# A change to a kernel

A Trainium2 kernel in Tile. Each change is traced through the code before it is run; then its result is given, and at the end why.

## The inputs

From the reference program:

~~~python
kernel_name = 'mk_adaln_ffn_d1_seqx_r4_50c2d7'
_drawn_inputs = setup_inputs
def setup_inputs(seed: int=0):
    np.random.seed(seed)
    _w = jnp.asarray
    def _rec_inputs():
        import jax
        import jax.numpy as jnp
        _rk = jax.random.key(seed)
        x = -1.394e-06 + 0.9999 * jax.random.normal(jax.random.fold_in(_rk, 1), (16, 256, 512), jnp.float32)
        _lenS = 256 - jax.random.randint(jax.random.fold_in(_rk, 7), (16,), 0, max(1, 256 // 4) + 1, jnp.int32)
        _lenS2 = 256 - jax.random.randint(jax.random.fold_in(_rk, 8), (16,), 0, max(1, 256 // 4) + 1, jnp.int32)
        cond_2048 = -0.00499425 + 1.0058 * jax.random.normal(jax.random.fold_in(_rk, 11), (16, 512), jnp.float32)
        return (x, cond_2048)
    x, cond_2048 = _rec_inputs()
    def _L0_cond_setup():
        import jax, jax.numpy as jnp
        import numpy as np
        B, T, D = (16, 128, 512)
        key = jax.random.key(seed)
        k0, k1, k2, k3 = jax.random.split(key, 4)
        scale = 1.0 / np.sqrt(D)
        return {'initial_state': jax.random.normal(k0, (B, D), jnp.float32), 'inputs': jax.random.normal(k1, (B, T, D), jnp.float32), 'W_ih': jax.random.normal(k2, (D, 3 * D), jnp.float32) * scale, 'W_hh': jax.random.normal(k3, (D, 3 * D), jnp.float32) * scale, 'b_ih': jnp.zeros((3 * D,), jnp.float32), 'b_hh': jnp.zeros((3 * D,), jnp.float32)}
    _L0_cond_all = _L0_cond_setup()
    _L0_cond_in = {k: v for k, v in _L0_cond_all.items() if k in ('W_ih', 'W_hh', 'b_ih', 'b_hh')}
    del _L0_cond_all
    def _L0_ffn_setup():
        import jax, jax.numpy as jnp
        import numpy as np
        NUM_EXPERTS = 16
        C = 1.0
        key = jax.random.key(seed)
        k1, k2, k3 = jax.random.split(key, 3)
        b, s, h = (4, 512, 512)
        return {'x': jax.random.normal(k1, (b, s, h), dtype=jnp.float32), 'router_w': jax.random.normal(k2, (h, NUM_EXPERTS), dtype=jnp.float32) * 0.02, 'router_b': jnp.zeros((NUM_EXPERTS,), dtype=jnp.float32), 'expert_w': jax.random.normal(k3, (h, h), dtype=jnp.float32) * 0.02, 'expert_b': jnp.zeros((h,), dtype=jnp.float32)}
    _L0_ffn_all = _L0_ffn_setup()
    _L0_ffn_in = {k: v for k, v in _L0_ffn_all.items() if k in ('router_w', 'router_b', 'expert_w', 'expert_b')}
    del _L0_ffn_all
    return {'x': x, 'cond_2048': cond_2048, 'L0_cond_W_ih': _L0_cond_in['W_ih'], 'L0_cond_W_hh': _L0_cond_in['W_hh'], 'L0_cond_b_ih': _L0_cond_in['b_ih'], 'L0_cond_b_hh': _L0_cond_in['b_hh'], 'L0_ffn_router_w': _L0_ffn_in['router_w'], 'L0_ffn_router_b': _L0_ffn_in['router_b'], 'L0_ffn_expert_w': _L0_ffn_in['expert_w'], 'L0_ffn_expert_b': _L0_ffn_in['expert_b']}
def setup_inputs(seed=0):
    import zlib
    import numpy as np
    out = dict(_drawn_inputs(seed))
    spreads = {'L0_cond_b_ih': (0.0, 0.8),
     'L0_cond_b_hh': (0.0, 0.8),
     'L0_ffn_router_b': (0.0, 0.8),
     'L0_ffn_expert_b': (0.0, 0.718)}
    factors = {'cond_2048': 8.0, 'L0_cond_W_hh': 4.561, 'L0_ffn_router_w': 3.627}
    for name, (base, spread) in spreads.items():
        noise = np.random.default_rng([zlib.crc32(name.encode()), seed]).standard_normal(out[name].shape)
        drawn = base * np.exp(spread * noise) if base else spread * noise
        out[name] = jnp.asarray(drawn.astype(out[name].dtype))
    for name, factor in factors.items():
        out[name] = (out[name] * factor).astype(out[name].dtype)
    return out
~~~

## The kernel

This version passes the check below.

~~~python
from contextlib import ExitStack
import concourse.bass as bass
import concourse.tile as tile
from concourse import mybir
from concourse.masks import make_identity
from concourse._compat import with_exitstack
F32 = mybir.dt.float32
BF16 = mybir.dt.bfloat16
F16 = mybir.dt.float16
I32 = mybir.dt.int32
AF = mybir.ActivationFunctionType
ALU = mybir.AluOpType
AX = mybir.AxisListType
@with_exitstack
def kernel_body(
    ctx: ExitStack,
    tc: tile.TileContext,
    x: bass.AP,
    cond: bass.AP,
    w_ih: bass.AP,
    w_hh: bass.AP,
    b_ih: bass.AP,
    b_hh: bass.AP,
    router_w: bass.AP,
    router_b: bass.AP,
    expert_w: bass.AP,
    expert_b: bass.AP,
    out: bass.AP,
):
    nc = tc.nc
    B, T, D = x.shape
    E = router_w.shape[1]
    P = 128
    QD = 32
    KC = D // P
    TG = P // B
    NG = T // TG
    TOPK = min(B * T // E, B * T)
    const = ctx.enter_context(tc.tile_pool(name="const", bufs=1))
    xs = const.tile([P, NG, D], F32, name="xs")
    ht = const.tile([P, NG, KC, P], F32, name="ht")
    HD = D // 2
    ewr = const.tile([P, KC, E + D], F32, name="ewr")
    rb = const.tile([P, E], F32, name="rb")
    lg = const.tile([P, E, NG], F32, name="lg")
    eb = const.tile([P, D], F32, name="eb")
    tot = const.tile([P, NG], F32, name="tot")
    QG = NG * E // P
    GH = P // E
    ident = const.tile([P, P], F32, name="ident")
    same_f = const.tile([P, P], F32, name="same_f")
    same_h = const.tile([P, P], F16, name="same_h")
    before_f = const.tile([P, P], F32, name="before_f")
    row_of = const.tile([P, GH], F32, name="row_of")
    ones_b = const.tile([P, B], F32, name="ones_b")
    zero = const.tile([P, QD], BF16, name="zero")
    nc.gpsimd.memset(zero, 0.0)
    def make_masks():
        make_identity(nc, ident)
        nc.gpsimd.memset(ones_b, 1.0)
        shift = GH.bit_length() - 1
        at = xs[:, NG - 7, 0:3].bitcast(I32)
        nc.gpsimd.iota(at[:, 0:1], pattern=[[0, 1]], base=0, channel_multiplier=1)
        nc.vector.tensor_single_scalar(at[:, 1:2], at[:, 0:1], shift, ALU.logical_shift_right)
        nc.vector.tensor_single_scalar(at[:, 2:3], at[:, 0:1], GH - 1, ALU.bitwise_and)
        at_f = xs[:, NG - 8, 0:3]
        nc.vector.tensor_copy(at_f, at)
        to_i = xs[:, NG - 9, 0 : 2 * P].bitcast(I32).rearrange("p (o e h) -> p o e h", o=2, h=GH)
        nc.gpsimd.iota(to_i[:, 0, :, :], pattern=[[1, E], [0, GH]], base=0, channel_multiplier=0)
        nc.gpsimd.iota(to_i[:, 1, :, :], pattern=[[0, E], [1, GH]], base=0, channel_multiplier=0)
        to = xs[:, NG - 10, 0 : 2 * P].rearrange("p (o n) -> p o n", o=2)
        nc.vector.tensor_copy(to, to_i.rearrange("p o e h -> p o (e h)"))
        nc.vector.tensor_scalar(same_f, to[:, 0, :], at_f[:, 1:2], None, ALU.is_equal)
        nc.vector.tensor_copy(same_h, same_f)
        nc.vector.tensor_scalar(before_f, to[:, 1, :], at_f[:, 2:3], None, ALU.is_gt)
        nc.vector.tensor_tensor(before_f, before_f, same_f, ALU.mult)
        nc.vector.tensor_scalar(row_of, to[:, 1, 0:GH], at_f[:, 2:3], None, ALU.is_equal)
    def begin_sums(bank):
        n = bank.shape[-1]
        for j in range(KC):
            nc.tensor.matmul(
                bank[QD * j : QD * (j + 1)],
                zero,
                zero[:, 0:E].unsqueeze(1).to_broadcast([P, n // E, E]),
                start=True,
                stop=True,
                tile_position=(0, QD * j),
            )
    late_groups = [g for g in range(NG) if g % 2 or g == NG - 2]
    def wide(g):
        return ht[:, g, :, :].rearrange("p k d -> p (k d)")
    ps_m = ctx.enter_context(tc.tile_pool(name="ps_m", bufs=2, space=bass.MemoryType.PSUM))
    def late_part(g, pe, part):
        k, h = divmod(part, 2)
        cols = slice(HD * h, HD * (h + 1))
        for j in range(KC):
            q = slice(QD * j, QD * (j + 1))
            nc.tensor.matmul(
                pe[q, cols],
                ht[:, g, k, q],
                ewr[:, k, E:][:, cols],
                start=False,
                stop=(k == KC - 1),
                tile_position=(0, QD * j),
                skip_group_check=True,
            )
    late = []
    late_sums = {}
    late_done = []
    gated = []
    def late_begin(pool, fresh=True):
        g = late_groups[len(late_done) + len(late)]
        pe = pool.tile([P, D], F32, name="pe", tag="pe")
        if fresh:
            begin_sums(pe)
        nc.scalar.copy(pe, eb)
        late.append((g, pe))
    def late_parts():
        for i, g in enumerate(late_groups):
            _, pe = late[0]
            for part in range(2 * KC):
                late_part(g, pe, part)
                if part == KC and i + 2 < len(late_groups):
                    n = (i + 2) % 5
                    late_begin(ps_m if n < 2 else late_pool[0], fresh=i < 3)
                if part == 2 * KC - 1:
                    late.pop(0)
                    late_done.append(g)
                    if gated:
                        late_sums[g] = pe
                    else:
                        nc.scalar.copy(wide(g), pe)
                yield
    late_pool = []
    parts = late_parts()
    def expert_for(n):
        for _ in range(n):
            next(parts, None)
    with (
        tc.tile_pool(name="wts", bufs=1) as wts,
        tc.tile_pool(name="xa", bufs=1) as xap,
        tc.tile_pool(name="xT", bufs=2) as xtp,
        tc.tile_pool(name="gates", bufs=1) as gp,
        tc.tile_pool(name="states", bufs=1) as sp,
        tc.tile_pool(name="ps_g", bufs=1, space=bass.MemoryType.PSUM) as ps_g,
    ):
        hs = sp.tile([P, KC, 2 * TG + 1, B], F32, name="hs")
        def slot(s):
            return 1 + (s - 1) % (2 * TG) if s else 0
        wih = wts.tile([P, KC, 3, D], F32, name="wih")
        whh = wts.tile([P, KC, 3, D], F32, name="whh")
        bias = wts.tile([P, 3, P], F32, name="bias")
        nb = wts.tile([P, P + E], F32, name="nb")
        b_raw = xs[0:2, NG - 4 : NG - 1, :]
        b_n = xs[0:1, NG - 1, :]
        b_r = xs[0:1, NG - 6, 0:E]
        c0 = xs[:, NG - 5, 0:P]
        ones = wts.tile([2, QD], F32, name="ones")
        nc.vector.memset(ones, 1.0)
        ra = [ps_g.tile([P, 2, P], F32, name=f"ra{i}") for i in range(2)]
        hn = [ps_g.tile([P, P + E], F32, name=f"hn{i}") for i in range(2)]
        zz = [ps_g.tile([P, P], F32, name=f"zz{i}") for i in range(2)]
        def quadrant(j, m=QD):
            return slice(QD * j, QD * j + m)
        def columns(ap, j):
            return ap.rearrange("p (c j i) -> p j c i", j=KC, i=QD)[:, j]
        def load_rows(dst, src, form):
            rows = src.rearrange(form, c=KC)
            for h in range(2):
                ks = slice(KC // 2 * h, KC // 2 * (h + 1))
                queues[h].dma_start(out=dst[:, ks, :], in_=rows[:, ks, :])
        xT = {}
        def load_xa(g, xa, j, qs):
            for o in range(2):
                q = QD * j + B * o
                qs[o].dma_start(
                    out=xa[q : q + B],
                    in_=x[:, g * TG + o : (g + 1) * TG : 2, j * P : (j + 1) * P],
                )
        def load_x(g, j, s):
            cols = slice(j * P, (j + 1) * P)
            nc.gpsimd.tensor_copy(xs[0:1, g, cols][:, 0:1], hs[0:1, 0, slot(s), 0:1])
            nc.sync.dma_start(out=xs[:, g, cols], in_=x[:, g * TG : (g + 1) * TG, cols])
        def new_xa():
            return xap.tile([P, TG // 2, P], F32, name="xa")
        def turn_x(g, xa, pairs=slice(0, TG // 2)):
            if g not in xT:
                xT[g] = xtp.tile([P, TG // 2, P], F32, name="xt")
            nc.vector.transpose(
                xT[g][:, pairs, :].rearrange("p q (c r) -> p q c r", c=KC),
                xa[:, pairs, :].rearrange("p q (i c) -> p q c i", c=KC),
            )
        queues = (nc.sync, nc.scalar)
        ET = mybir.EngineType
        xa0 = new_xa()
        xa1 = new_xa()
        with tc.manual_schedule(engines={ET.SP, ET.Activation, ET.Pool}):
            def load_pair(p, qs):
                for j in range(KC):
                    qs[j % 2].dma_start(
                        out=xa0[quadrant(j), p, :],
                        in_=x[:, 2 * p : 2 * p + 2, j * P : (j + 1) * P].rearrange("b o d -> o b d"),
                    )
            for i, gate in enumerate((0, 2, 1)):
                load_rows(wih[:, :, i, :], w_ih[:, gate * D : (gate + 1) * D], "(p c) n -> p c n")
            for gate in (0, 2, 1):
                load_rows(whh[:, :, gate, :], w_hh[:, gate * D : (gate + 1) * D], "(c p) n -> p c n")
            load_pair(0, (nc.gpsimd, nc.gpsimd))
            for dst, src in (
                (b_raw[0:1], b_ih.rearrange("(o g d) -> o g d", o=1, d=D)),
                (b_raw[1:2], b_hh.rearrange("(o g d) -> o g d", o=1, d=D)),
                (b_n, b_hh[2 * D :].rearrange("(o d) -> o d", o=1)),
                (b_r, router_b.rearrange("(o e) -> o e", o=1)),
            ):
                nc.gpsimd.dma_start(out=dst, in_=src)
            nc.gpsimd.memset(c0, 0.0)
            for j in range(KC):
                nc.gpsimd.dma_start(
                    out=c0[QD * j : QD * j + B, :].rearrange("b (c i) -> b c i", c=KC), in_=columns(cond, j)
                )
            load_pair(1, (nc.gpsimd, nc.gpsimd))
            for p in range(2, TG // 2):
                load_pair(p, (nc.sync, nc.sync))
            for j in range(KC):
                load_xa(1, xa1, j, (nc.sync, nc.sync))
            nc.sync.dma_start(out=ewr[:, :, E:], in_=expert_w.rearrange("(c p) n -> p c n", c=KC))
            nc.sync.dma_start(out=ewr[:, :, 0:E], in_=router_w.rearrange("(c p) n -> p c n", c=KC))
            nc.sync.dma_start(out=eb, in_=expert_b.rearrange("(o d) -> o d", o=1).to_broadcast([P, D]))
            nc.sync.dma_start(out=rb, in_=router_b.rearrange("(o e) -> o e", o=1).to_broadcast([P, E]))
        def biases(i):
            for dst, rows in (
                (ra[i][:, 0, :], b_raw[:, 0, :]),
                (ra[i][:, 1, :], b_raw[0:1, 2, :]),
                (hn[i][:, 0:P], b_n),
                (hn[i][:, P:], b_r),
                (zz[i], b_raw[:, 1, :]),
            ):
                for j in range(KC):
                    nc.tensor.matmul(
                        dst[quadrant(j)],
                        ones[0 : rows.shape[0]],
                        columns(rows, j) if rows.shape[-1] == D else rows,
                        start=False,
                        stop=True,
                        tile_position=(0, QD * j),
                        skip_group_check=True,
                    )
        turned = gp.tile([P, P], F32, name="nT")
        def of_step(ap, odd):
            return ap.rearrange("p (c q b) -> p c q b", q=2, b=B)[:, :, odd, :]
        def gather(g):
            n = TG - 1 if g == NG - 1 else TG
            at = slot(g * TG + 1)
            for k in range(KC):
                nc.gpsimd.tensor_copy(
                    ht[:, g, k, :].rearrange("p (b t) -> p b t", t=TG)[:, :, 0:n],
                    hs[:, k, at : at + n, :].rearrange("p t b -> p b t"),
                )
        def less_max(g, l):
            mx = gp.tile([P, 1], F32, name="mx")
            nc.vector.tensor_reduce(mx, l, AX.X, ALU.max)
            nc.vector.tensor_scalar(lg[:, :, g], l, mx, None, ALU.subtract)
        def logits(g, pl):
            for k in range(KC):
                for j in range(KC):
                    nc.tensor.matmul(
                        pl[quadrant(j)],
                        ht[:, g, k, quadrant(j)],
                        ewr[:, k, 0:E],
                        start=False,
                        stop=(k == KC - 1),
                        tile_position=(0, QD * j),
                        skip_group_check=True,
                    )
        pes = {}
        def expert(g, unit):
            quarter, k = divmod(unit, KC)
            if unit == 0:
                pes[g] = [ps_m.tile([P, D], F32, name="pe", tag="pe")[:, 0:n] for n in (E + HD, HD)]
            pe = pes[g][quarter // 2]
            w = pe.shape[-1] // 2
            at = w * (quarter % 2)
            src = at + (E + HD) * (quarter // 2)
            for j in range(KC):
                nc.tensor.matmul(
                    pe[quadrant(j), at : at + w],
                    ht[:, g, k, quadrant(j)],
                    ewr[:, k, src : src + w],
                    start=(k == 0),
                    stop=(k == KC - 1),
                    tile_position=(0, QD * j),
                )
        def expert_done(g):
            l = gp.tile([P, E], F32, name="l")
            nc.vector.tensor_tensor(l, pes[g][0][:, 0:E], rb, ALU.add)
            less_max(g, l)
            for h, pe in enumerate(pes[g]):
                d = slice(HD * h, HD * (h + 1))
                nc.vector.tensor_tensor(wide(g)[:, d], pe if h else pe[:, E:], eb[:, d], ALU.add)
        def preset(p):
            nc.scalar.copy(ra[p % 2], bias[:, 0:2, :])
            nc.scalar.copy(hn[p % 2], nb)
            nc.scalar.copy(zz[p % 2], bias[:, 2, :])
        def x_part(p, k, z):
            g, pair = divmod(p, TG // 2)
            lhs = xT[g][:, pair, QD * k : QD * (k + 1)]
            for j in range(KC):
                q = quadrant(j)
                dst, rhs = (
                    (zz[p % 2][q], columns(wih[:, k, 2, :], j))
                    if z
                    else (ra[p % 2][q], columns(wih[:, k, 0:2, :].rearrange("p g d -> p (g d)"), j))
                )
                nc.tensor.matmul(
                    dst, lhs, rhs, start=False, stop=(k == KC - 1), tile_position=(0, QD * j), skip_group_check=True
                )
        def h_part(s, gate, ks):
            p, odd = divmod(s, 2)
            m = QD if odd else B
            dst, gate_ = {"r": (ra[p % 2][:, 0, :], 0), "z": (zz[p % 2], 1), "n": (hn[p % 2][:, 0:P], 2)}[gate]
            for k in ks:
                lhs = hs[:, k, slot(s) - odd : slot(s) + 1, :].rearrange("p t b -> p (t b)")
                for j in range(KC):
                    nc.tensor.matmul(
                        dst[quadrant(j, m)],
                        lhs,
                        columns(whh[:, k, gate_, :], j),
                        start=False,
                        stop=(k == KC - 1),
                        tile_position=(0, QD * j),
                        skip_group_check=True,
                    )
        idle = ps_m.tile([P, D], F32, name="idle", tag="pe")
        def keep_clock(n):
            for _ in range(n):
                begin_sums(idle)
        with tc.manual_schedule(engines={ET.PE, ET.DVE}):
            for i in range(2):
                for bank in (ra[i].rearrange("p g d -> p (g d)"), hn[i], zz[i]):
                    begin_sums(bank)
            keep_clock(16)
            turn_x(0, xa0, slice(0, 1))
            for z in (False, True):
                for k in range(KC):
                    x_part(0, k, z)
            keep_clock(2)
            biases(1)
            biases(0)
            keep_clock(2)
            nc.vector.tensor_copy(bias[:, 0:2, :], ra[1])
            nc.vector.tensor_copy(nb, hn[1])
            nc.vector.tensor_copy(bias[:, 2, :], zz[1])
            turn_x(0, xa0, slice(1, 2))
            for z in (False, True):
                for k in range(KC):
                    x_part(1, k, z)
            nc.vector.transpose(turned, c0)
            nc.vector.tensor_copy(hs[:, :, 0, :], of_step(turned, 0))
        make_masks()
        xa_next = xa1
        first, second = range(KC // 2), range(KC // 2, KC)
        def deferred(g):
            return g in late_groups
        with tc.manual_schedule(engines={ET.PE, ET.Activation, ET.DVE, ET.Pool, ET.SP}):
            units = []
            for s in range(T):
                p, odd = divmod(s, 2)
                g, c = divmod(s, TG)
                for ks in (first, second):
                    h_part(s, "r", ks)
                    h_part(s, "n", ks)
                h_part(s, "z", range(KC))
                if g and c == 0:
                    gather(g - 1)
                    if not deferred(g - 1):
                        units = [(g - 1, unit) for unit in range(16)]
                apart = g and c < 2 and deferred(g - 1)
                if 2 <= s < T - 2:
                    n_ra = 2 if apart else 3
                    for k in range(n_ra, KC) if odd else range(n_ra):
                        x_part(p + 1, k, False)
                    if odd:
                        for k in range(KC):
                            x_part(p + 1, k, True)
                if apart and c == 0:
                    logits(g - 1, hn[(p + 1) % 2][:, P:])
                elif not apart:
                    for _ in range(2 if c == TG - 2 else 1):
                        if units:
                            expert(*units.pop(0))
                r = gp.tile([P, P], F32, name="r")
                nc.scalar.activation(r, ra[p % 2][:, 0, :], AF.Sigmoid)
                halves = [
                    (half, slice(QD * ks[0], QD * (ks[-1] + 1)), slice(ks[0], ks[-1] + 1))
                    for half, ks in enumerate((first, second))
                ]
                t, n, nT, zT = (
                    [gp.tile([P, P // 2], F32, name=f"{name}{half}") for half in range(2)]
                    for name in ("t", "n", "nT", "zT")
                )
                u, v = (
                    [gp.tile([P, KC // 2, B], F32, name=f"{name}{half}") for half in range(2)]
                    for name in ("u", "v")
                )
                zs = gp.tile([P, P], F32, name="zs")
                for half, cols, ks in halves:
                    nc.vector.tensor_tensor(t[half], r[:, cols], hn[p % 2][:, cols], ALU.mult)
                for half, cols, ks in halves:
                    nc.vector.tensor_tensor(t[half], t[half], ra[p % 2][:, 1, cols], ALU.add)
                for half, cols, ks in halves:
                    nc.scalar.activation(n[half], t[half], AF.Tanh)
                nc.scalar.activation(zs, zz[p % 2], AF.Sigmoid)
                def turn_n(half):
                    nc.vector.transpose(nT[half], n[half])
                def turn_z(half):
                    nc.vector.transpose(zT[half], zs[:, halves[half][1]])
                def less_n(half):
                    nc.vector.tensor_tensor(
                        u[half], hs[:, halves[half][2], slot(s), :], of_step(nT[half], odd), ALU.subtract
                    )
                def by_z(half):
                    nc.vector.tensor_tensor(v[half], u[half], of_step(zT[half], odd), ALU.mult)
                def plus_n(half):
                    nc.vector.tensor_tensor(
                        hs[:, halves[half][2], slot(s + 1), :], v[half], of_step(nT[half], odd), ALU.add
                    )
                for f, half in (
                    (turn_n, 0), (turn_n, 1), (less_n, 0), (turn_z, 0), (less_n, 1),
                    (by_z, 0), (plus_n, 0), (turn_z, 1), (by_z, 1), (plus_n, 1),
                ):
                    f(half)
                if odd and p + 2 < T // 2:
                    preset(p + 2)
                if s == 1:
                    turn_x(0, xa0, slice(2, TG // 2))
                if apart and c == 0:
                    less_max(g - 1, hn[(p + 1) % 2][:, P:])
                if g > 1 and c == TG - 1 and not deferred(g - 2):
                    expert_done(g - 2)
                if c == 3 and g + 1 < NG:
                    turn_x(g + 1, xa_next)
                if c < KC:
                    load_x(g, c, s)
                elif g + 2 < NG:
                    if c == KC:
                        xa_next = new_xa()
                    j = c - KC
                    nc.gpsimd.tensor_copy(xa_next[quadrant(j), 0, 0:1], hs[quadrant(j), 0, slot(s), 0:1])
                    load_xa(g + 2, xa_next, j, (nc.sync, nc.sync))
                if s == T - 2:
                    gather(NG - 1)
                if s in (T - 6, T - 4):
                    late_begin(ps_m)
            old, new = slice(0, NG - 1), slice(NG - 1, NG)
            def softmax(gs):
                nc.vector.reciprocal(tot[:, gs], tot[:, gs])
                n = gs.stop - gs.start
                nc.vector.tensor_tensor(
                    lg[:, :, gs], lg[:, :, gs], tot[:, gs].unsqueeze(1).to_broadcast([P, E, n]), ALU.mult
                )
            def exp_sum(gs):
                nc.scalar.activation(lg[:, :, gs], lg[:, :, gs], AF.Exp)
                nc.vector.tensor_reduce(tot[:, gs], lg[:, :, gs].rearrange("p e g -> p g e"), AX.X, ALU.add)
            nc.vector.tensor_copy(
                ht[:, NG - 1, :, :].rearrange("p k (b t) -> p k b t", t=TG)[:, :, :, TG - 1], hs[:, :, slot(T), :]
            )
            logits(NG - 1, hn[(T // 2) % 2][:, P:])
            expert_for(4)
            exp_sum(old)
            less_max(NG - 1, hn[(T // 2) % 2][:, P:])
            softmax(old)
            exp_sum(new)
            softmax(new)
    with (
        tc.tile_pool(name="route", bufs=1) as rt,
        tc.tile_pool(name="work", bufs=2) as wk,
        tc.tile_pool(name="ps_s", bufs=1, space=bass.MemoryType.PSUM) as ps_s,
        tc.tile_pool(name="ps_c", bufs=1, space=bass.MemoryType.PSUM) as ps_c,
        tc.tile_pool(name="ps_n", bufs=1, space=bass.MemoryType.PSUM) as ps_n,
        tc.tile_pool(name="ps_e", bufs=3, space=bass.MemoryType.PSUM) as ps_e,
    ):
        late_pool.append(ps_e)
        sT = rt.tile([P, QG * P], F32, name="sT")
        ge = rt.tile([P, QG * P], BF16, name="ge")
        at_least = rt.tile([P, QG * P], F32, name="at_least")
        by_row = lambda ap: ap.rearrange("p (q b t) -> p b q t", q=QG, b=B)
        by_step = lambda ap: ap.rearrange("p b (q t) -> p b q t", q=QG)
        def count(at, name):
            cnt = wk.tile([P, 1], F16, name=name)
            with nc.allow_low_precision("whole numbers up to a row's length, exact in float16"):
                nc.vector.tensor_scalar(
                    ge, sT, at.bitcast(F32), None, ALU.is_ge, ALU.add, accum_out=cnt
                )
            return cnt
        def by_bits(known, high, low, counts, meanwhile):
            below = (1 << low) - 1
            cand = wk.tile([P, 1], I32, name="cand")
            nc.vector.memset(cand, known | 1 << high)
            for bit in range(high, low - 1, -1):
                cnt = count(cand, "cnt")
                n = counts[:, bit - low : bit - low + 1]
                nc.tensor.matmul(n, same_h, cnt, start=True, stop=True)
                meanwhile(bit)
                off = wk.tile([P, 1], I32, name="off")
                nc.vector.tensor_scalar(off, n, float(TOPK), float(1 << bit), ALU.is_lt, ALU.mult)
                nxt = wk.tile([P, 1], I32, name="cand")
                if bit == low and not below:
                    nc.vector.tensor_tensor(nxt, cand, off, ALU.bitwise_xor)
                else:
                    nc.vector.scalar_tensor_tensor(
                        nxt, cand, 1 << (bit - 1) if bit > low else below, off,
                        ALU.bitwise_or, ALU.bitwise_xor,
                    )
                cand = nxt
            return cand
        def above(counts):
            n = counts.shape[-1]
            too_few = rt.tile([P, n], F32, name="too_few")
            nc.vector.tensor_copy(too_few, counts)
            nc.vector.scalar_tensor_tensor(too_few, too_few, float(TOPK), too_few, ALU.is_lt, ALU.mult)
            room = rt.tile([P, 1], F32, name="room")
            nc.vector.tensor_reduce(room, too_few, AX.X, ALU.max)
            nc.vector.tensor_scalar(room, room, -1.0, float(TOPK), ALU.mult, ALU.add)
            return room
        def sum_weights(q, pg):
            nc.tensor.matmul(pg[:, q, :], at_least[:, q * P : (q + 1) * P], row_of, start=True, stop=True)
        def gate_of(pg):
            gate = rt.tile([P, NG], F32, name="gate")
            nc.vector.tensor_copy(
                gate.rearrange("p (h q) -> p h q", q=QG), pg.rearrange("p q h -> p h q")
            )
            return gate
        def store(g, sums, gate):
            nc.vector.scalar_tensor_tensor(
                xs[:, g, :], sums, gate[:, g : g + 1], xs[:, g, :], ALU.mult, ALU.add
            )
            nc.sync.dma_start(out=out[:, g * TG : (g + 1) * TG, :], in_=xs[:, g, :])
        HIGH, LOW, KNOWN = 27, 11, 3 << 28
        NTOP = 8
        flag = rt.tile([1, 1], I32, name="flag")
        order = rt.tile([P, NTOP], F32, name="order")
        for i in range(NTOP):
            nc.gpsimd.memset(order[:, i : i + 1], float(i + 1))
        with tc.manual_schedule(engines={ET.PE, ET.Activation, ET.DVE}):
            ps = ps_s.tile([P, QG, P], F32, name="ps", tag="s")
            ps_last = ps_n.tile([P, P], F32, name="ps_last", tag="n")
            lg_f = lg.rearrange("p e g -> p (e g)")
            for q in range(QG - 1):
                nc.tensor.transpose(ps[:, q, :], lg_f[:, q :: QG], ident)
            nc.tensor.transpose(ps_last, lg_f[:, QG - 1 :: QG], ident)
            nc.scalar.copy(sT[:, 0 : (QG - 1) * P], ps[:, 0 : QG - 1, :].rearrange("p q n -> p (q n)"))
            nc.vector.tensor_copy(sT[:, (QG - 1) * P :], ps_last)
            counts = ps_c.tile([P, HIGH - LOW + 1], F32, name="counts")
            top = by_bits(KNOWN, HIGH, LOW, counts, lambda bit: expert_for(2 + bit % 2))
            nc.vector.scalar_tensor_tensor(at_least, sT, top.bitcast(F32), sT, ALU.is_le, ALU.mult)
            most = rt.tile([P, NTOP], F32, name="most")
            nc.vector.max(out=most, in_=at_least)
            spread = rt.tile([P, GH, NTOP], F32, name="spread")
            nc.vector.tensor_tensor(
                spread,
                row_of.unsqueeze(2).to_broadcast([P, GH, NTOP]),
                most.unsqueeze(1).to_broadcast([P, GH, NTOP]),
                ALU.mult,
            )
            expert_for(2)
            all_most = ps_n.tile([P, GH * NTOP], F32, name="all_most", tag="n")
            nc.tensor.matmul(all_most, same_f, spread.rearrange("p h n -> p (h n)"), start=True, stop=True)
            expert_for(3)
            room = above(counts)
            nc.vector.max(out=most, in_=all_most)
            kth = rt.tile([P, 1], F32, name="kth")
            nc.vector.scalar_tensor_tensor(
                order, order, room, most, ALU.is_equal, ALU.mult, accum_out=kth
            )
            pg = ps_s.tile([P, QG, GH], F32, name="pg", tag="s")
            for q in range(QG):
                part = slice(q * P, (q + 1) * P)
                nc.vector.scalar_tensor_tensor(at_least[:, part], sT[:, part], kth, sT[:, part], ALU.is_ge, ALU.mult)
                sum_weights(q, pg)
                if q % 2:
                    expert_for(1)
            gate = gate_of(pg)
            gated.append(True)
            for i, g in enumerate([g for g in range(NG) if g not in late_groups] + late_groups):
                while g in late_groups and g not in late_done:
                    expert_for(1)
                store(g, late_sums.get(g, wide(g)), gate)
                if i == NG - 4:
                    n = ps_n.tile([P, 1], F32, name="n", tag="n")
                    nc.tensor.matmul(n, same_h, count(kth, "cnt"), start=True, stop=True)
                    wrong = wk.tile([P, 1], F16, name="wrong")
                    nc.vector.tensor_scalar(wrong, n, float(TOPK), None, ALU.not_equal)
                    n_wrong = ps_n.tile([1, 1], F32, name="n_wrong", tag="n")
                    nc.tensor.matmul(n_wrong, wrong, wrong, start=True, stop=True)
                    nc.vector.tensor_copy(flag, n_wrong)
        again = nc.values_load(flag, min_val=0, max_val=P)
        with tc.If(again > 0):
            keep = rt.tile([P, B, QG * TG], F32, name="keep")
            nc.gpsimd.memset(keep, 1.0)
            nc.gpsimd.memset(keep[:, :, 0:1], 0.0)
            for g in range(NG):
                nc.sync.dma_start(out=xs[:, g, :], in_=x[:, g * TG : (g + 1) * TG, :])
            counts = ps_c.tile([P, 30], F32, name="counts")
            kth = by_bits(0, 29, 0, counts, lambda bit: None).bitcast(F32)
            eq = rt.tile([P, B, QG * TG], F32, name="eq")
            nc.vector.tensor_scalar(by_step(eq), by_row(sT), kth, None, ALU.is_equal)
            rank = rt.tile([P, B, QG * TG], F32, name="rank")
            nc.vector.tensor_tensor_scan(
                rank.rearrange("p b t -> p (b t)"),
                keep.rearrange("p b t -> p (b t)"),
                eq.rearrange("p b t -> p (b t)"),
                0.0,
                ALU.mult,
                ALU.add,
            )
            row = rt.tile([P, B], F32, name="row")
            nc.vector.tensor_scalar(row, rank[:, :, QG * TG - 1], -1.0, None, ALU.mult)
            upto = rt.tile([P, B], F32, name="upto")
            nc.vector.tensor_tensor_scan(upto, ones_b, row, 0.0, ALU.mult, ALU.add)
            nc.vector.tensor_tensor(upto, upto, row, ALU.subtract)
            n_first = ps_n.tile([P, B], F32, name="n_first", tag="n")
            nc.tensor.matmul(n_first, before_f, row, start=True, stop=False)
            nc.tensor.matmul(n_first, same_f, upto, start=False, stop=True)
            nc.vector.scalar_tensor_tensor(at_least, sT, kth, sT, ALU.is_ge, ALU.mult)
            nc.vector.tensor_tensor(rank, rank, eq, ALU.mult)
            last = rt.tile([P, B], F32, name="last")
            nc.vector.tensor_scalar(last, n_first, above(counts), 0.0, ALU.add, ALU.max)
            nc.vector.tensor_tensor(
                rank, rank, last.unsqueeze(2).to_broadcast([P, B, QG * TG]), ALU.is_le
            )
            pg = ps_s.tile([P, QG, GH], F32, name="pg", tag="s")
            for q in range(QG):
                nc.vector.tensor_tensor(
                    by_row(at_least)[:, :, q, :], by_step(rank)[:, :, q, :], by_row(at_least)[:, :, q, :], ALU.mult
                )
                sum_weights(q, pg)
            gate = gate_of(pg)
            for g in range(NG):
                sums = wide(g)
                if g in late_sums:
                    sums = ps_e.tile([P, D], F32, name="pe", tag="pe")
                    begin_sums(sums)
                    nc.scalar.copy(sums, eb)
                    for part in range(2 * KC):
                        late_part(g, sums, part)
                store(g, sums, gate)
_INS = [
    "x", "cond_2048", "L0_cond_W_ih", "L0_cond_W_hh", "L0_cond_b_ih", "L0_cond_b_hh",
    "L0_ffn_router_w", "L0_ffn_router_b", "L0_ffn_expert_w", "L0_ffn_expert_b",
]
_OUTS = [((16, 256, 512), "float32")]
def kernel(**inputs):
    import numpy as _np
    import concourse.bacc as _bacc
    import concourse.tile as _tile
    from concourse import mybir as _mybir
    from concourse.bass_utils import run_bass_kernel_spmd as _run
    nc = _bacc.Bacc("TRN2", target_bir_lowering=False, num_devices=1)
    arrays, args = {}, []
    for name in _INS:
        a = _np.ascontiguousarray(inputs[name])
        arrays[f"in_{name}_dram"] = a
        args.append(nc.dram_tensor(f"in_{name}_dram", a.shape, _mybir.dt.from_np(a.dtype), kind="ExternalInput").ap())
    for i, (shape, dtype) in enumerate(_OUTS):
        dt = _mybir.dt.from_np(_np.dtype(dtype))
        args.append(nc.dram_tensor(f"out_{i}_dram", shape, dt, kind="ExternalOutput").ap())
    with _tile.TileContext(nc) as tc:
        kernel_body(tc, *args)
    r = _run(nc, [arrays], core_ids=[0])
    got = tuple(r.results[0][f"out_{i}_dram"] for i in range(len(_OUTS)))
    return got[0]
~~~

## The check

Each version is built for the chip and then run in the instruction-level simulator with its race detector on. The run must end, and the outputs must be finite and agree with the reference within bounds. A version can fail by a data race, a semaphore race, a deadlock, NaN or inf, wrong values, a read of memory that it has not written, or a refusal by the build. The simulator fills memory that was never written with NaN and refuses most reads of bytes that still belong to an earlier tile. Tile gives a tile its slot at its first write; tiles of one tag take their slots in the order in which the code first writes them, while other ready work may be reordered; a deadlock over slots is found when the kernel is built.

## Change 1, to the kernel above

~~~diff
--- before.py
+++ after.py
@@ -41,7 +41,6 @@
     ht = const.tile([P, NG, KC, P], F32, name="ht")
     HD = D // 2
     ewr = const.tile([P, KC, E + D], F32, name="ewr")
-    rb = const.tile([P, E], F32, name="rb")
     lg = const.tile([P, E, NG], F32, name="lg")
     eb = const.tile([P, D], F32, name="eb")
     tot = const.tile([P, NG], F32, name="tot")
@@ -86,7 +85,8 @@
                 stop=True,
                 tile_position=(0, QD * j),
             )
-    late_groups = [g for g in range(NG) if g % 2 or g == NG - 2]
+    early_groups = [0, 1, 2] + [g for g in range(KC, NG - KC) if g % KC < 2]
+    late_groups = [g for g in range(NG) if g not in early_groups]
     def wide(g):
         return ht[:, g, :, :].rearrange("p k d -> p (k d)")
     ps_m = ctx.enter_context(tc.tile_pool(name="ps_m", bufs=2, space=bass.MemoryType.PSUM))
@@ -150,15 +150,17 @@
         wih = wts.tile([P, KC, 3, D], F32, name="wih")
         whh = wts.tile([P, KC, 3, D], F32, name="whh")
         bias = wts.tile([P, 3, P], F32, name="bias")
-        nb = wts.tile([P, P + E], F32, name="nb")
+        nb = wts.tile([P, 2 * P], F32, name="nb")
         b_raw = xs[0:2, NG - 4 : NG - 1, :]
         b_n = xs[0:1, NG - 1, :]
         b_r = xs[0:1, NG - 6, 0:E]
         c0 = xs[:, NG - 5, 0:P]
         ones = wts.tile([2, QD], F32, name="ones")
         nc.vector.memset(ones, 1.0)
+        ones_r = xs[0:1, NG - 6, P : 2 * P]
+        nc.vector.memset(ones_r, 1.0)
         ra = [ps_g.tile([P, 2, P], F32, name=f"ra{i}") for i in range(2)]
-        hn = [ps_g.tile([P, P + E], F32, name=f"hn{i}") for i in range(2)]
+        hn = [ps_g.tile([P, 2 * P], F32, name=f"hn{i}") for i in range(2)]
         zz = [ps_g.tile([P, P], F32, name=f"zz{i}") for i in range(2)]
         def quadrant(j, m=QD):
             return slice(QD * j, QD * j + m)
@@ -226,7 +228,6 @@
             nc.sync.dma_start(out=ewr[:, :, E:], in_=expert_w.rearrange("(c p) n -> p c n", c=KC))
             nc.sync.dma_start(out=ewr[:, :, 0:E], in_=router_w.rearrange("(c p) n -> p c n", c=KC))
             nc.sync.dma_start(out=eb, in_=expert_b.rearrange("(o d) -> o d", o=1).to_broadcast([P, D]))
-            nc.sync.dma_start(out=rb, in_=router_b.rearrange("(o e) -> o e", o=1).to_broadcast([P, E]))
         def biases(i):
             for dst, rows in (
                 (ra[i][:, 0, :], b_raw[:, 0, :]),
@@ -236,10 +237,11 @@
                 (zz[i], b_raw[:, 1, :]),
             ):
                 for j in range(KC):
+                    router = dst.shape[-1] == P and rows.shape[-1] == E
                     nc.tensor.matmul(
-                        dst[quadrant(j)],
-                        ones[0 : rows.shape[0]],
-                        columns(rows, j) if rows.shape[-1] == D else rows,
+                        dst[quadrant(j, E if router else QD)],
+                        rows if router else ones[0 : rows.shape[0]],
+                        ones_r if router else columns(rows, j),
                         start=False,
                         stop=True,
                         tile_position=(0, QD * j),
@@ -256,50 +258,69 @@
                     ht[:, g, k, :].rearrange("p (b t) -> p b t", t=TG)[:, :, 0:n],
                     hs[:, k, at : at + n, :].rearrange("p t b -> p b t"),
                 )
-        def less_max(g, l):
-            mx = gp.tile([P, 1], F32, name="mx")
-            nc.vector.tensor_reduce(mx, l, AX.X, ALU.max)
-            nc.vector.tensor_scalar(lg[:, :, g], l, mx, None, ALU.subtract)
-        def logits(g, pl):
-            for k in range(KC):
-                for j in range(KC):
+        def logits(pl, ks, groups=range(KC), t=slice(0, TG)):
+            by_t = lambda ap: ap.rearrange("p (b t) -> p b t", t=TG)[:, :, t]
+            for k in ks:
+                for g in groups:
+                    q = quadrant(g % KC, E)
+                    n = slice(0, P) if t == slice(0, TG) else None
                     nc.tensor.matmul(
-                        pl[quadrant(j)],
-                        ht[:, g, k, quadrant(j)],
+                        pl[q, n] if n else by_t(pl[q]),
                         ewr[:, k, 0:E],
+                        ht[:, g, k, n] if n else by_t(ht[:, g, k, :]),
                         start=False,
                         stop=(k == KC - 1),
-                        tile_position=(0, QD * j),
+                        tile_position=(0, QD * (g % KC)),
                         skip_group_check=True,
                     )
+        def last_logits(pl):
+            j = KC - 1
+            for k in range(KC):
+                nc.tensor.matmul(
+                    pl[quadrant(j, E)].rearrange("p (b t) -> p b t", t=TG)[:, :, TG - 1],
+                    ewr[:, k, 0:E],
+                    hs[:, k, slot(T), :],
+                    start=False,
+                    stop=(k == KC - 1),
+                    tile_position=(0, QD * j),
+                    skip_group_check=True,
+                )
+        def less_max(h, pl):
+            l = gp.tile([P, KC, QD], F32, name="l")
+            nc.vector.transpose(l.rearrange("p c e -> p (c e)"), pl)
+            mx = gp.tile([P, KC], F32, name="mx")
+            nc.vector.tensor_reduce(mx, l[:, :, 0:E], AX.X, ALU.max)
+            nc.vector.tensor_tensor(
+                lg[:, :, KC * h : KC * (h + 1)],
+                l[:, :, 0:E].rearrange("p c e -> p e c"),
+                mx.unsqueeze(1).to_broadcast([P, E, KC]),
+                ALU.subtract,
+            )
         pes = {}
         def expert(g, unit):
             quarter, k = divmod(unit, KC)
             if unit == 0:
-                pes[g] = [ps_m.tile([P, D], F32, name="pe", tag="pe")[:, 0:n] for n in (E + HD, HD)]
-            pe = pes[g][quarter // 2]
-            w = pe.shape[-1] // 2
-            at = w * (quarter % 2)
-            src = at + (E + HD) * (quarter // 2)
+                pes[g] = ps_m.tile([P, D], F32, name="pe", tag="pe")
+            at = P * quarter
             for j in range(KC):
                 nc.tensor.matmul(
-                    pe[quadrant(j), at : at + w],
+                    pes[g][quadrant(j), at : at + P],
                     ht[:, g, k, quadrant(j)],
-                    ewr[:, k, src : src + w],
+                    ewr[:, k, E + P * quarter : E + P * (quarter + 1)],
                     start=(k == 0),
                     stop=(k == KC - 1),
                     tile_position=(0, QD * j),
                 )
-        def expert_done(g):
-            l = gp.tile([P, E], F32, name="l")
-            nc.vector.tensor_tensor(l, pes[g][0][:, 0:E], rb, ALU.add)
-            less_max(g, l)
-            for h, pe in enumerate(pes[g]):
-                d = slice(HD * h, HD * (h + 1))
-                nc.vector.tensor_tensor(wide(g)[:, d], pe if h else pe[:, E:], eb[:, d], ALU.add)
+        def expert_done(g, half):
+            d = slice(HD * half, HD * (half + 1))
+            to = xs[:, NG - 4, :] if g == 0 else wide(g)
+            nc.vector.tensor_tensor(to[:, d], pes[g][:, d], eb[:, d], ALU.add)
+        def with_logits(p):
+            return p % (KC * TG // 2) == 1 or p == T // 2 - 2
         def preset(p):
             nc.scalar.copy(ra[p % 2], bias[:, 0:2, :])
-            nc.scalar.copy(hn[p % 2], nb)
+            n = 2 * P if with_logits(p) else P
+            nc.scalar.copy(hn[p % 2][:, 0:n], nb[:, 0:n])
             nc.scalar.copy(zz[p % 2], bias[:, 2, :])
         def x_part(p, k, z):
             g, pair = divmod(p, TG // 2)
@@ -338,7 +359,7 @@
             for i in range(2):
                 for bank in (ra[i].rearrange("p g d -> p (g d)"), hn[i], zz[i]):
                     begin_sums(bank)
-            keep_clock(16)
+            keep_clock(22)
             turn_x(0, xa0, slice(0, 1))
             for z in (False, True):
                 for k in range(KC):
@@ -359,10 +380,10 @@
         make_masks()
         xa_next = xa1
         first, second = range(KC // 2), range(KC // 2, KC)
-        def deferred(g):
-            return g in late_groups
         with tc.manual_schedule(engines={ET.PE, ET.Activation, ET.DVE, ET.Pool, ET.SP}):
-            units = []
+            units = [(g, unit) for g in early_groups for unit in range(16)]
+            n_units = len(units)
+            done = []
             for s in range(T):
                 p, odd = divmod(s, 2)
                 g, c = divmod(s, TG)
@@ -372,22 +393,26 @@
                 h_part(s, "z", range(KC))
                 if g and c == 0:
                     gather(g - 1)
-                    if not deferred(g - 1):
-                        units = [(g - 1, unit) for unit in range(16)]
-                apart = g and c < 2 and deferred(g - 1)
                 if 2 <= s < T - 2:
-                    n_ra = 2 if apart else 3
-                    for k in range(n_ra, KC) if odd else range(n_ra):
+                    for k in range(3, KC) if odd else range(3):
                         x_part(p + 1, k, False)
                     if odd:
                         for k in range(KC):
                             x_part(p + 1, k, True)
-                if apart and c == 0:
-                    logits(g - 1, hn[(p + 1) % 2][:, P:])
-                elif not apart:
-                    for _ in range(2 if c == TG - 2 else 1):
-                        if units:
-                            expert(*units.pop(0))
+                apart = g and g % KC == 0 and c < 2
+                taken = done.pop(0) if done else None
+                if apart:
+                    logits(hn[(p + 1) % 2][:, P:], (2 * c, 2 * c + 1), range(g - KC, g))
+                else:
+                    while units and n_units - len(units) < s - TG + 1:
+                        g_, unit = units.pop(0)
+                        expert(g_, unit)
+                        if unit == 15:
+                            done += [(g_, 0), (g_, 1)]
+                if s == T - 2:
+                    logits(hn[0][:, P:], range(KC), range(NG - KC, NG - 1))
+                if s == T - 1:
+                    logits(hn[0][:, P:], range(KC), range(NG - 1, NG), slice(0, TG - 1))
                 r = gp.tile([P, P], F32, name="r")
                 nc.scalar.activation(r, ra[p % 2][:, 0, :], AF.Sigmoid)
                 halves = [
@@ -433,10 +458,12 @@
                     preset(p + 2)
                 if s == 1:
                     turn_x(0, xa0, slice(2, TG // 2))
-                if apart and c == 0:
-                    less_max(g - 1, hn[(p + 1) % 2][:, P:])
-                if g > 1 and c == TG - 1 and not deferred(g - 2):
-                    expert_done(g - 2)
+                if apart and odd:
+                    less_max(g // KC - 1, hn[(p + 1) % 2][:, P:])
+                    if g == KC:
+                        nc.gpsimd.tensor_copy(wide(0), xs[:, NG - 4, :])
+                if taken:
+                    expert_done(*taken)
                 if c == 3 and g + 1 < NG:
                     turn_x(g + 1, xa_next)
                 if c < KC:
@@ -451,7 +478,7 @@
                     gather(NG - 1)
                 if s in (T - 6, T - 4):
                     late_begin(ps_m)
-            old, new = slice(0, NG - 1), slice(NG - 1, NG)
+            old, new = slice(0, NG - KC), slice(NG - KC, NG)
             def softmax(gs):
                 nc.vector.reciprocal(tot[:, gs], tot[:, gs])
                 n = gs.stop - gs.start
@@ -461,13 +488,13 @@
             def exp_sum(gs):
                 nc.scalar.activation(lg[:, :, gs], lg[:, :, gs], AF.Exp)
                 nc.vector.tensor_reduce(tot[:, gs], lg[:, :, gs].rearrange("p e g -> p g e"), AX.X, ALU.add)
+            last_logits(hn[0][:, P:])
             nc.vector.tensor_copy(
                 ht[:, NG - 1, :, :].rearrange("p k (b t) -> p k b t", t=TG)[:, :, :, TG - 1], hs[:, :, slot(T), :]
             )
-            logits(NG - 1, hn[(T // 2) % 2][:, P:])
             expert_for(4)
             exp_sum(old)
-            less_max(NG - 1, hn[(T // 2) % 2][:, P:])
+            less_max(NG // KC - 1, hn[0][:, P:])
             softmax(old)
             exp_sum(new)
             softmax(new)
@@ -542,14 +569,15 @@
         for i in range(NTOP):
             nc.gpsimd.memset(order[:, i : i + 1], float(i + 1))
         with tc.manual_schedule(engines={ET.PE, ET.Activation, ET.DVE}):
-            ps = ps_s.tile([P, QG, P], F32, name="ps", tag="s")
+            ps = ps_s.tile([P, KC, P], F32, name="ps", tag="s")
             ps_last = ps_n.tile([P, P], F32, name="ps_last", tag="n")
             lg_f = lg.rearrange("p e g -> p (e g)")
-            for q in range(QG - 1):
-                nc.tensor.transpose(ps[:, q, :], lg_f[:, q :: QG], ident)
-            nc.tensor.transpose(ps_last, lg_f[:, QG - 1 :: QG], ident)
-            nc.scalar.copy(sT[:, 0 : (QG - 1) * P], ps[:, 0 : QG - 1, :].rearrange("p q n -> p (q n)"))
-            nc.vector.tensor_copy(sT[:, (QG - 1) * P :], ps_last)
+            for c in range(KC - 1):
+                nc.tensor.transpose(ps[:, c, :], lg_f[:, c :: KC], ident)
+            nc.tensor.transpose(ps_last, lg_f[:, KC - 1 :: KC], ident)
+            by_block = sT.rearrange("p (q c i) -> p c q i", q=QG, c=KC)
+            nc.scalar.copy(by_block[:, 0 : KC - 1], ps[:, 0 : KC - 1, :].rearrange("p c (q i) -> p c q i", q=QG))
+            nc.vector.tensor_copy(by_block[:, KC - 1], ps_last.rearrange("p (q i) -> p q i", q=QG))
             counts = ps_c.tile([P, HIGH - LOW + 1], F32, name="counts")
             top = by_bits(KNOWN, HIGH, LOW, counts, lambda bit: expert_for(2 + bit % 2))
             nc.vector.scalar_tensor_tensor(at_least, sT, top.bitcast(F32), sT, ALU.is_le, ALU.mult)
~~~

### Trace

1. Hunks in order.
- `rb` goes: 64 B of `const`, its DMA and its reader.
- `early_groups`/`late_groups` are redefined.
- `nb` and both `hn` tiles widen to 256 columns; `ones_r` is a view of `xs[0:1, 26, 128:256]`.
- `biases` gives the router bias as stationary operand against `ones_r`.
- `logits` is turned (experts on partitions); `last_logits` and a transposing `less_max` are new.
- `expert` uses one `pe` tile per group; `expert_done` works in halves, group 0 via `xs[:, 28, :]`.
- `preset` copies 256 columns only for `with_logits(p)`.
- `keep_clock(22)`; the recurrence loop draws units from one list.
- `old`/`new` split at column 28; the score transposes feed `sT` by blocks.

2. Constants: B=16, T=256, D=512, E=16, KC=4, TG=8, NG=32, QG=4, GH=8, TOPK=256. Early groups are 0, 1, 2, 4, 5, 8, 9, 12, 13, 16, 17, 20, 21, 24, 25 (15). Late groups are the other 17, as many as before, so the number of parts that `expert_for` draws is unchanged. The old names `rb` and `deferred` have no reader left. Closed.

3. Does SBUF still fit? Bytes per partition.
- `const`: 65536+65536+8448+2048+2048+128+512+512+256+512+32+64+64 = 145696.
- `wts`: 24576+24576+1536+1024+128 = 51840, running 197536.
- `xa` 2048 and `xT` 4096: 203680.
- `gates`: `nT` 512, `mx` padded 32, `l` 512, `r` 512, eight halves of 256 = 2048, four of 128 = 512, `zs` 512, together 4640, running 208320.
- `hs`: 4·17·16·4 = 4352, total 212672.

The Trainium skill's SBUF page gives 224 KiB less 16 KiB of descriptor scratch, about 208 KiB = 212992. The sum leaves 320 bytes. It fits by that account, though thinly; small builder constants are not printed, so a residual risk stays.

4. PSUM in the first phase: `ra` 2, `hn` 2 (1 KiB each, still one bank), `zz` 2, `ps_m` 2, eight banks. Later, `ps` is [128, 4, 128] fp32, exactly 2 KiB as before. Closed.

5. Router bias: who writes the operands? `nc.vector.memset(ones_r, 1.0)` fills columns 128..255 of row 26; `b_r` is columns 0..15 of the same row, by DMA, disjoint. The mask scratch is rows 22 to 25. `router` holds only for `dst = hn[i][:, P:]` with `rows = b_r`. The matmul is lhsT [1,16], rhs [1,128], out [16,128] at partitions 32j..32j+15, a legal shape. The upper 16 partitions of each quadrant hold zero, because `begin_sums(bank)` covers 256 columns (16·16) of all 32 partitions. `tensor_copy(nb, hn[1])` is 256 to 256. Closed.

6. Is the logits area seeded each time? At s=32, p=16, the target is `hn[1]`. `preset(17)` runs at s=31, and 17%16=1 gives the full 256 columns. s=33 adds k=2,3 to the same bank. Middle: s=128, p+1=65, 65%16=1. Last regular: s=224, p+1=113, 113%16=1. The end uses `hn[0]`: `preset(126)` runs at s=249 and takes the second clause, and nothing presets `hn[0]` after it. No start flag touches `hn` after `begin_sums`, so the bits stay set and matmuls add to the ACT-written bias, as the Trainium skill's PSUM page states for set bits. Closed.

7. Are the `ht` inputs there? At s=32 `gather(3)` is emitted before `logits(..., range(0, 4))`. At s=254 groups 28..30 are taken; `gather(30)` ran at s=248. `gather(31)` is at the end of s=254 with n=7 (states 249..255), and s=255 reads `slice(0, 7)`. The remaining column t=7 comes from `hs[:, k, slot(256)=16, :]` in `last_logits`, with output [16,16] of stride 8. All eight columns are complete before `less_max(7, ...)`. Closed.

8. Can `expert_done` overwrite `ht` before logits read it? The pop rule is popped < s−7. Group 0 runs s=8..23, done at 24/25, which precedes the logits at 32/33. The code diverts it: `to = xs[:, NG - 4, :] if g == 0`, copied back at s=33 after both logits halves. Group 1 ends s=39, done 40/41, after 33. Group 4 (index 3) ends s=71 against logits at 64/65. Group 8 (index 5) ends 103 against 96/97. Group 12 ends 135 against 129, 16 ends 167 against 161, 20 ends 199 against 193, 24 ends 231 against 225. Group 25 ends 247, done 248/249. Every other group is later in its block. Closed.

9. Scratch row 28: `b_raw` was consumed in `biases`, long before s=24. Both halves are written before the Pool copy at s=33; the row is reloaded from `x` only from s=224, after a Pool touch in `load_x`. Tile's history orders these accesses. No race.

10. Are gathers ahead of units? Group 4 starts s=56, gathered at 40; 8 starts 88, gathered 72; 24 starts 216, gathered 200. At an `apart` step nothing is popped, and the `while` catches up two steps later. Slots: `idle`, then one `pe` per 16 steps with two buffers. The tile of index n is finished at 16n+25, while index n+2 first writes at about 16n+40. `late_begin` at 250 and 252 follows the last done at 249. No cycle over slots.

11. `expert` writes four quarters with `start=(k == 0)` in one bank. Each start clears bits, not data, and earlier quarters are already complete; reads come after unit 15. Values stay. Weights are `E + 128·quarter`, the right expert columns.

12. `less_max`: the 32×32 block transpose takes partition 32j+e, column 32c+i to partition 32j+i, column 32c+e. PSUM is readable by VectorE, and output `l` is SBUF fp32. The Trainium skill lists DVE transpose as SBUF to SBUF and does not say that a PSUM source is refused; this is a second residual risk. Inputs at e≥16 are zeros, written. Then `lg[32j+i, e, 4h+c]` is group 4h+j, token 32c+i. Maximum and subtraction shapes are [P,4] and [P,16,4]. Columns 0..27 are filled by h=0..6, matching `old`.

13. Does `sT` keep its former order? `lg_f[:, c :: 4]` lists e·8+h, so `ps[e·8+h, c, 32j+i]`. `by_block[:, c]` writes `sT[:, 128·q + 32c + i]` with q=j. The former layout was row e·8+g//4, column 128·(g%4)+token; here g//4=h, g%4=j, token=32c+i. Identical, so `gate_of`, `by_row` and the fallback branch stay correct. ACT gets partition plus three dims, legal.

14. PSUM conflicts: `less_max` at s=33 reads the `hn[1]` bank; the next PE write there is s=34, ordered by Tile's same-bank tracking. The Pool copy touches SBUF only.

15. Forecast: no fault found. The riskiest new access is the early overwrite of group 0's `ht`, closed by the diversion through `xs[:, NG - 4, :]`; the 320-byte margin and the PSUM-source transpose are what remains. The version should pass.

Verdict before the run: it passes the check (chance of passing: 85 in 100).

### Result

The version passed the check. It also gave the right result on a Trainium2 chip.

## Why change 1 passed

A near version read memory that it had not written, or went out of bounds:

~~~text
RuntimeError: Attempt to read data for psum tensor pe_2100 (id: 9) accessed memory that's potentially conflicting with
  - idle_161 (line 354, id: 7)
~~~

From that version to this one:

~~~diff
--- before.py
+++ after.py
@@ -300,7 +300,7 @@
         def expert(g, unit):
             quarter, k = divmod(unit, KC)
-            if unit % 8 == 0:
-                pes[g] = ps_m.tile([P, D], F32, name="pe", tag="pe")[:, 0:HD]
-            at = P * (quarter % 2)
+            if unit == 0:
+                pes[g] = ps_m.tile([P, D], F32, name="pe", tag="pe")
+            at = P * quarter
             for j in range(KC):
                 nc.tensor.matmul(
@@ -315,5 +315,5 @@
             d = slice(HD * half, HD * (half + 1))
             to = xs[:, NG - 4, :] if g == 0 else wide(g)
-            nc.vector.tensor_tensor(to[:, d], pes[g], eb[:, d], ALU.add)
+            nc.vector.tensor_tensor(to[:, d], pes[g][:, d], eb[:, d], ALU.add)
         def with_logits(p):
             return p % (KC * TG // 2) == 1 or p == T // 2 - 2
@@ -384,5 +384,5 @@
             units = [(g, unit) for g in early_groups for unit in range(16)]
             n_units = len(units)
-            done = None
+            done = []
             for s in range(T):
                 p, odd = divmod(s, 2)
@@ -401,6 +401,5 @@
                             x_part(p + 1, k, True)
                 apart = g and g % KC == 0 and c < 2
-                taken = done
-                done = None
+                taken = done.pop(0) if done else None
                 if apart:
                     logits(hn[(p + 1) % 2][:, P:], (2 * c, 2 * c + 1), range(g - KC, g))
@@ -409,9 +408,7 @@
                         g_, unit = units.pop(0)
                         expert(g_, unit)
-                        if unit % 8 == 7:
-                            done = (g_, unit // 8)
-                            break
+                        if unit == 15:
+                            done += [(g_, 0), (g_, 1)]
                 if s == T - 2:
-                    gather(NG - 1)
                     logits(hn[0][:, P:], range(KC), range(NG - KC, NG - 1))
                 if s == T - 1:
@@ -478,4 +475,6 @@
                     nc.gpsimd.tensor_copy(xa_next[quadrant(j), 0, 0:1], hs[quadrant(j), 0, slot(s), 0:1])
                     load_xa(g + 2, xa_next, j, (nc.sync, nc.sync))
+                if s == T - 2:
+                    gather(NG - 1)
                 if s in (T - 6, T - 4):
                     late_begin(ps_m)
~~~

Most easily broken is which tile `expert_done` reads. `taken` is popped first, then `expert` runs, then `expert_done(*taken)` in the same step. `pes[g]` is now bound once per group, at `if unit == 0:`, and halves are queued only at `if unit == 15:`. For group 0 that is s=23, read at 24 and 25. The `pe` allocated at s=24 goes under key 1 and into the other slot; index 2 starts at s=40.

The near version rebound `pes[g]` at `unit % 8 == 0` and queued `(g_, 0)` after unit 7. In the next step unit 8 made a second tile and wrote only its columns 0 to 127. `expert_done(g, 0)` then read `pes[g]`, 256 columns of that new tile, so columns 128 to 255 had no write of its own. `idle` took the first of two `ps_m` slots, group 0's first `pe` the second, and its second `pe` the slot of `idle`. The message names exactly such a pair, `pe_2100` and `idle_161`; that `pe_2100` is this second tile is likely, since the message does not print its source line.

The repair also moves `gather(NG - 1)` to the end of s=254. Before that step's `plus_n` it would copy `slot(255)` while state 255 is not yet written. That is a separate fault of values, which this message does not report and which step 7 closes for the passing version.

The deciding rule is the simulator's, from the message: most reads of bytes still belonging to an earlier tile are refused, and `expert_done`'s was such a read. The rebinding comes from the code.

The trace in hindsight. The forecast was right. Steps 8, 10 and 11 carried it: units end at s=23 for group 0, index n is done at 16n+25, index n+2 starts at 16n+40, and "reads come after unit 15". These close the timing and the slots, but no step asked which tile `pes[g]` names when `expert_done` runs after `expert`, and step 15 ranked another access as the riskiest. The build settles the 320-byte margin of step 3, which rested on unprinted builder constants. The simulator and chip runs settle step 12's doubt about a VectorE transpose from PSUM for this shape.

To carry over. When a deferred read goes through a dictionary entry, check that no allocation issued between queuing and reading rebinds that key, and that every column read was written in the tile the key then names.
